# A change to a kernel

A Trainium2 kernel in raw Bass. Each change is traced through the code before it is run; then its result is given, and at the end why.

## The inputs

The reference program's inputs, by name, type and shape:

~~~text
L0_attn_x: float32 [8, 512, 256]
L0_attn_qkv_w: float32 [768, 256]
L0_attn_qkv_b: float32 [768]
L0_attn_w1w: float32 [64, 256]
L0_attn_w2w: float32 [64, 256]
L0_attn_r1w: float32 [64, 256]
L0_attn_r2w: float32 [64, 256]
L0_attn_memv_w: float32 [256, 256]
L0_attn_memv_b: float32 [256]
L0_attn_memg_w: float32 [16, 256]
L0_attn_memg_b: float32 [16]
L0_attn_mem_scale: float32 [16]
L0_attn_iter_mix: float32 []
L0_attn_out_w: float32 [256, 256]
L0_attn_out_b: float32 [256]
L0_attn_decay_logits: float32 [16]
L0_ffn_w1: float32 [4, 256, 1024]
L0_ffn_b1: float32 [4, 1024]
L0_ffn_w2: float32 [4, 1024, 256]
L0_ffn_b2: float32 [4, 256]
L0_ffn_wr: float32 [256, 4]
L0_ffn_br: float32 [4]
~~~

## The kernel

This version passes the check below. Parts that the changes do not touch are left out, as marked.

~~~python
from contextlib import ExitStack
import numpy as np
import concourse.bass as bass
from concourse import mybir
F32, F16, BF16, I32 = mybir.dt.float32, mybir.dt.float16, mybir.dt.bfloat16, mybir.dt.int32
ACT = mybir.ActivationFunctionType
ALU = mybir.AluOpType
AX = mybir.AxisListType
P = 128
B, T, D, H = 8, 512, 256, 16
DH = D // H
KC = D // P
# ... lines 13 to 15 left out
W_SCALE = 64.0
# ... lines 17 to 24 left out
E, F = 4, 1024
N = B * T
HC = F // P
ROWS = 256
TILES = 2 * N // ROWS + E - 1
# ... lines 30 to 43 stand in the diff
UNITS_STORED = (2, 3, 4, 0, 5, 1, 6, 7)
SCALED_BY = {0: "aaaa", 1: "aaaa", 2: "pppp", 3: "pppp", 4: "ppdp", 5: "ppdp", 6: "aapd", 7: "aapd", 8: "dada"}
CHUNK = 1024
CHUNKS = 4
# ... lines 48 to 72 left out
def stages_of_the_tail():
    tail = {
# ... lines 75 to 90 left out
        (16, 0): [("x1_rows", 2)], (16, 1): [("x1_rows", 3)],
# ... lines 92 to 97 stand in the diff
    def __init__(self, k, a, b):
# ... lines 99 to 106 left out
    def value(self):
        return self.k * self.a + self.b
def value(i):
    return i.value() if isinstance(i, Count) else i
class Counter:
    def __init__(self, eng, apart=False):
        self.eng, self.apart, self.k, self.product, self.sums, self.turn = eng, apart, None, {}, [], 0
    def __call__(self, count):
        if isinstance(count, int):
            return count
        eng = self.eng
# ... lines 118 to 137 left out
def attention_and_ffn(nc, x_tok, x_tr, w_proj, qk_bias, v_bias, mem_bias, gate_bias, mem_scale, iter_mix, decay_logits, w_out,
                      out_bias, w_route, b_route, w_1, b_1, w_2, b_2, out):
    ctx = ExitStack()
    with ctx:
        sb = lambda name, shape, dt: ctx.enter_context(nc.sbuf_tensor(name, shape, dt))
        ps = lambda name: ctx.enter_context(nc.psum_tensor(name, [P, 512], F32))
        sem = lambda name: ctx.enter_context(nc.semaphore(name))
        dram = lambda name, shape, dt: nc.dram_tensor(name, shape, dt, kind="Internal").ap()
# ... lines 146 to 148 left out
        slots = dram("slots", (E * REGION, ROW), F32)
        sums = dram("sums", (N + ROWS, D), F32)
        c_rows = dram("c_rows", (E, D), F32)
        def carve(arena, at, shape, dt):
            size = 4 if dt in (F32, I32) else 2
            n = int(np.prod(shape))
            flat = arena[:, at // 4:at // 4 + n * size // 4]
            flat = flat if dt == F32 else flat.bitcast(dt)
            if len(shape) > 1:
                axes = " ".join(f"a{m}" for m in range(len(shape)))
                flat = flat.rearrange(f"p ({axes}) -> p {axes}", **{f"a{m}": shape[m] for m in range(len(shape))})
            return flat, at + n * size
        arena_a = sb("arena_a", [P, 73728 // 4], F32)
        arena_b = sb("arena_b", [P, 59552 // 4], F32)
# ... lines 163 to 167 left out
        decay_t, at = carve(arena_a, at, (H, 2 * P), F32)
        mv_even, at = carve(arena_a, at, (C, D), F32)
        probs, after_probs = carve(arena_b, 0, (10, T), F32)
        w_stage, _ = carve(arena_b, 0, (KC, COL_END), F32)
        w_hi, at = carve(arena_b, after_probs, (KC, COL_END), F16)
        w_lo, at = carve(arena_b, at, (KC, COL_END), F16)
        x_f, at = carve(arena_b, at, (KC, T), F32)
# ... lines 175 to 178 left out
        qk_parts, at = carve(arena_b, at, (4, 2, T), F16)
        before_v_aug = at
        v_aug, at = carve(arena_b, at, (C, H, 32), F32)
        w_ffn, _ = carve(arena_a, 0, (E * CHUNKS * 2 * CHUNK,), F16)
        w_by_expert = w_ffn.rearrange("p (e w) -> p e w", e=E)
        w_raw, _ = carve(arena_a, 2 * 4 * CHUNK, (E * CHUNKS, CHUNK), F32)
        raw_chunks = lambda n, m=1: w_raw[:, n:n + m, :]
        g_hi, g_lo, xt_hi, xt_lo, rows_x, y_out = ([None, None] for _ in range(6))
        at = 0
# ... lines 188 to 190 left out
        g_32, at = carve(arena_b, at, (4, ROWS), F32)
        assert at <= after_probs
        at = after_probs
# ... lines 194 to 198 left out
        base, at = carve(arena_b, at, (E, D), F32)
        b2_all, at = carve(arena_b, at, (E, D), F32)
        c_sum, at = carve(arena_b, at, (D,), F32)
        tau, at = carve(arena_b, at, (TABLE,), F32)
        over, at = carve(arena_b, at, (TABLE,), F32)
        in_expert, at = carve(arena_b, at, (TABLE,), F32)
        tokens_of, at = carve(arena_b, at, (TABLE,), F32)
        rows_to, at = carve(arena_b, at, (TABLE,), F32)
        wrapped, at = carve(arena_b, at, (TABLE,), F32)
        past, at = carve(arena_b, at, (E - 1, TABLE,), F32)
        b1_now, at = carve(arena_b, at, (2, HC,), F32)
        gate_now, at = carve(arena_b, at, (2, 2,), F32)
        gate_part, at = carve(arena_b, at, (3, 2,), F32)
        token_now, at = carve(arena_b, at, (2, 2,), I32)
        ALL_BLOCKS = BLOCKS + KEPT_BLOCKS
        bst_f, at = carve(arena_b, at, (ALL_BLOCKS, 6), F32)
        mean_var_f, at = carve(arena_b, at, (ALL_BLOCKS, 2), F32)
# ... lines 216 to 234 stand in the diff
        mask_st = sb("mask_st", [P, P], BF16)
        mask_ts = sb("mask_ts", [P, T], F32)
        before = sb("before", [P, P], BF16)
# ... lines 238 to 250 left out
        tab_f = sb("tab_f", [P, 4, TABLE], F32)
        tab_i = sb("tab_i", [P, 3, TABLE], I32)
# ... lines 253 to 261 left out
        tile_no = sb("tile_no", [P, TABLE], F32)
        lane = sb("lane", [P, C], F32)
# ... lines 264 to 288 left out
        rows_kept = res_of[0]
# ... lines 290 to 325 left out
        place = sb("place", [P, C, E], F32)
# ... lines 327 to 336 left out
        n_tiles = sb("n_tiles", [P, E], F32)
        count = sb("count", [P, E], F32)
        more = sb("more", [P, E], F32)
        less_tiles = sb("less_tiles", [P, E], F32)
        last_tile = sb("last_tile", [P, 1], F32)
        st_ps = [ps(f"st{n}") for n in range(2)]
        sm_ps = [ps(f"sm{n}") for n in range(3)]
        pv_ps = ps("pv")
        y_ps = [pv_ps, sm_ps[2]]
        ms_ps = [ps(f"ms{n}") for n in range(2)]
# ... lines 347 to 378 left out
        rows_x_in = [sem(f"rows_x_in{n}") for n in range(2)]
        xt_ready, xt_hi_s, xt_lo_s, row_info, u_ready, gelu_done, ghi_done, hid_done = map(sem, (
            "xt_ready", "xt_hi_s", "xt_lo_s", "row_info", "u_ready", "gelu_done", "ghi_done", "hid_done"))
        y_ready, y_read, yg_done, added, b1_set, f_chain = map(sem, ("y_ready", "y_read", "yg_done", "added", "b1_set", "f_chain"))
# ... lines 383 to 387 left out
        kept_chain, kept_set, kept_rows_ready, same_done, kept_moved, kept_y_ready, kept_sum = map(sem, (
            "kept_chain", "kept_set", "kept_rows_ready", "same_done", "kept_moved", "kept_y_ready", "kept_sum"))
# ... lines 390 to 393 left out
        block = ctx.enter_context(nc.Block())
# ... lines 395 to 415 left out
        def tail(mine, t, point):
            for stage, n in tail_stages.get((t, point), ()) if isinstance(t, int) else ():
                if stage in mine:
                    mine[stage](n)
        def ffn_schedule(eng, tile, before_late):
# ... lines 421 to 430 stand in the diff
            return (n + C - 1) % C
        def blocks_for(engine, g):
            return [n for n in range(*GROUPS[g]) if SCALED_BY[n // UNIT][n % UNIT] == engine[0]]
        def done_by(engine, blocks):
            order = [n for g in range(len(GROUPS)) for n in blocks_for(engine, g)]
# ... lines 436 to 442 stand in the diff
            return (st_ps[0], st_ps[1], sm_ps[0], sm_ps[1])[hc % 4]
        maxima_blocks = (((0, 3, 0),), ((1, 3, 0),), ((0, 2, 0), (0, 0, 3 * P)), ((1, 2, 0), (1, 0, 3 * P)), ((0, 1, 0), (1, 1, 2 * P)))
        def later(i, n):
# ... lines 446 to 451 stand in the diff
        def _(sp):
            n_of = Counter(sp, apart=True)
            bc = lambda a, n: bass.AP(tensor=a.tensor, offset=0, ap=[[0, P], [1, n]])
            sp.dma_start(h_tmp[:, 0:1], decay_logits).then_inc(small_in, 16)
            sp.dma_start(alpha[:, 0:1], bc(iter_mix, 1)).then_inc(small_in, 16)
            def load_x(b):
                sp.dma_start(x_f[:, :, :], x_tr[:, bass.ds(value(b), 1), :, :].rearrange("p o k t -> p (o k) t")).then_inc(x_in, 16)
# ... lines 459 to 492 left out
            def rows_to_dram(a):
# ... lines 494 to 496 left out
                for m in range(4):
                    sp.wait_ge(qk_lo, n_of(4 * a + m + 1))
                    rows, order = ((q_rows, (1, 0)), (k_rows, (0, 1)))[m // 2]
# ... lines 500 to 510 left out
            def rows_from_dram(a, par, m):
# ... lines 512 to 518 left out
                for p in range(2):
# ... lines 520 to 522 left out
                    sp.dma_start(q[48:49, js], q_rows[p, 32:33, js]).then_inc(rows_in[m], 16)
# ... lines 524 to 531 stand in the diff
                    sp.wait_ge(order_done, 1)
                    for p in range(E):
                        expert_at.append(sp.value_load(order_i[0:1, p:p + 1], min_val=0, max_val=E - 1))
# ... lines 535 to 593 left out
            def tile(t, par, up, down):
                if up:
                    sp.wait_ge(xt_ready, n_of(t + 1))
                    sp.wait_ge(row_info, n_of(t + 1))
# ... lines 598 to 604 stand in the diff
                sp.wait_ge(scattered, 128 * B)
# ... lines 606 to 610 left out
            for n in range(2):
                sp.wait_ge(rows_x_in[n], 16 * ((TILES + 1 - n) // 2))
            sums_by_block = sums[0:N, :].rearrange("(c p) d -> p c d", p=P)
            out_by_block = out[0:N, :].rearrange("(c p) d -> p c d", p=P)
            sp.wait_ge(added, 32 * FIRST_KEPT)
            for n in (1, 0, 2, 3, 4):
                first, home = homes[n]
                sp.dma_start(home, sums_by_block[:, first:first + home.shape[1], :]).then_inc(fin_in[n], 16)
            for u in UNITS_STORED:
# ... lines 620 to 622 left out
                        sp.wait_ge(scaled, done_by(engine, blocks))
# ... lines 624 to 629 stand in the diff
            pool.memset(ident[:, :], 0.0).then_inc(pool_chain, 1)
# ... lines 631 to 635 left out
            def split_x(b, par):
                pool.wait_ge(xhi_done, n_of(b + 1))
                pool.tensor_tensor(x_lo[par][:, :, 2:], x_f[:, :, :], x_hi[par][:, :, 2:], ALU.subtract).then_inc(xlo_done, 1)
# ... lines 639 to 779 left out
            def tile(t, par, up, down):
                if down and not kept(t - 1):
                    for m in range(2):
                        pool.wait_ge(yg_done, n_of(2 * (t - 1) + m + 1))
                        if m == 0 and later(t, 2):
                            pool.wait_ge(added, n_of(32 * (t - 1)))
                        n_of.stand(t)
                        pool.indirect_dma_start(sums, bass.IndirectOffsetOnAxis(ap=token_now[:, 1 - par, m:m + 1], axis=0),
                                                y_out[1 - par][:, m, :], None, compute_op=ALU.add).then_inc(added, 16)
# ... lines 789 to 794 left out
# ... lines 795 to 832 stand in the diff
# ... lines 833 to 836 left out
            def split_x(a, par):
                act.wait_ge(x_in, n_of(16 * a + 16))
                act.activation(x_hi[par][:, :, 2:], x_f[:, :, :], ACT.Copy).then_inc(xhi_done, 1)
# ... lines 840 to 842 left out
            def weights(n):
# ... lines 844 to 847 left out
                act.activation(w_ffn[:, 2 * CHUNK * n:2 * CHUNK * n + CHUNK], raw_chunks(n)[:, 0, :], ACT.Copy, scale=W_SCALE).then_inc(whi_done, 1)
            def queries(a, m):
# ... lines 850 to 852 left out
                act.activation(qk_parts[:, m, 0, :], ms_ps[m % 2][:, :], ACT.Identity, bias=qk_b[:, m:m + 1]).then_inc(qk_hi, 1)
            def rows_high(t, par):
# ... lines 855 to 861 stand in the diff
# ... lines 862 to 964 left out
            act.activation(gb[:, :], b1_all[:, :, :].rearrange("p e c -> p (e c)"), ACT.Gelu).then_inc(gb_done, 1)
# ... lines 966 to 968 left out
            act.activation(gelu_warm[:, :], gb[:, 0:1], ACT.Gelu)
# ... lines 970 to 984 stand in the diff
# ... lines 985 to 987 left out
            def sums_of(g):
                first, end = GROUPS[g]
# ... lines 990 to 992 left out
                act.wait_ge(square_done, end - first)
                act.activation(sum_f[:, 0, first:end], sum_f[:, 0, first:end], ACT.Copy, scale=-1.0 / D).then_inc(square_done, 1)
            def squares_of(g):
                first, end = GROUPS[g]
# ... lines 997 to 999 left out
            def seed(g):
                first, end = GROUPS[g]
# ... lines 1002 to 1022 left out
        def _(pe):
# ... lines 1024 to 1032 left out
            def rows_of(t, par):
                if not later(t, 1):
                    pe.wait_ge(cs_read, 6 * B - 1)
                pe.wait_ge(rows_x_in[par], n_of(16 * half(t) + 16))
# ... lines 1037 to 1044 stand in the diff
                    reader = [(qk_lo, 4 * i + 3), (qk_lo, 4 * i + 4)]
# ... lines 1046 to 1204 left out
                def expert_of_nothing(_):
# ... lines 1206 to 1208 left out
                    for hc in range(HC):
                        for e in range(E):
                            rows = w2_raw[2 * e + hc // 4][:, hc % 4 // 2, D * (hc % 2):D * (hc % 2) + D]
# ... lines 1212 to 1228 left out
            for kc in range(KC):
                last = pe.matmul(pv_ps[:, 0:D], v_b[:, kc:kc + 1].broadcast_to([P, P]), w_o[:, kc, :], start=kc == 0, stop=kc == KC - 1)
            last.then_inc(bias_ready, 1)
            pe.wait_ge(w_hi_done, 2)
            pe.wait_ge(dve_const, 4)
# ... lines 1234 to 1251 stand in the diff
                    if hc >= 4 or later(t, 1):
                        pe.wait_ge(ghi_done, n_of(HC * t + hc - 3))
# ... lines 1254 to 1270 stand in the diff
                                             start=hc == 0 and m == 0 and n == 0, stop=hc == HC - 1 and n == 2, skip_group_check=True)
# ... lines 1272 to 1276 left out
                if up:
                    pe.wait_ge(xt_lo_s, n_of(t + 1))
# ... lines 1279 to 1285 left out
                    up_expert = bass.ds(pe.snap(expert_regs[1], min_val=0, max_val=E - 1), 1)
# ... lines 1287 to 1308 left out
        def _(dve):
# ... lines 1310 to 1362 left out
            def f(ins):
                links[0] += 1
                ins.then_inc(table_chain, 1)
            def f_wait():
                dve.wait_ge(table_chain, links[0])
# ... lines 1368 to 1403 left out
            def tiles_of(out, rows, more_rows):
                f(dve.tensor_scalar(n_tok, rows, more_rows, None, ALU.add))
                f_wait()
                f(dve.tensor_scalar(n_int, n_tok, ROWS.bit_length() - 1, None, ALU.arith_shift_right))
                f_wait()
                f(dve.tensor_copy(out, n_int))
                f_wait()
            def starts_of(tiles):
                f(dve.memset(starts[:, 0:1], 0.0))
                f(dve.tensor_copy(starts[:, 1:2], tiles[:, 0:1]))
                f_wait()
                for e in range(1, E):
                    f(dve.tensor_tensor(starts[:, e + 1:e + 2], starts[:, e:e + 1], tiles[:, e:e + 1], ALU.add))
                    f_wait()
            def by_position(out, n, first, steps):
                f(dve.tensor_scalar(out, past[:, 0, 0:n], steps[:, 0:1], first, ALU.mult, ALU.add))
                f_wait()
                for e in range(1, E - 1):
                    f(dve.scalar_tensor_tensor(out, past[:, e, 0:n], steps[:, e:e + 1], out, ALU.mult, ALU.add))
                    f_wait()
            def positions(at, n, now):
                for e in range(E - 1):
                    f(dve.tensor_scalar(past[:, e, 0:n], now, starts[:, e + 1:e + 2], None, ALU.is_ge))
                f_wait()
                f(dve.tensor_tensor(tab_f[:, 3, at:at + n], past[:, 0, 0:n], past[:, 1, 0:n], ALU.add))
                f_wait()
                f(dve.tensor_tensor(tab_f[:, 3, at:at + n], tab_f[:, 3, at:at + n], past[:, 2, 0:n], ALU.add))
                f_wait()
# ... lines 1432 to 1442 left out
            def early_table(part):
# ... lines 1444 to 1454 left out
                else:
                    f(dve.tensor_tensor(in_expert[:, 0:n], in_expert[:, 0:n], now, ALU.add))
                    f_wait()
                    f(dve.tensor_scalar(tokens_of[:, 0:n], in_expert[:, 0:n], float(ROWS), float(ROWS), ALU.mult, ALU.add))
                    experts(at, n)
                    f(dve.scalar_tensor_tensor(tab_f[:, 1, at:at + n], tab_f[:, 0, at:at + n], float(REGION), tokens_of[:, 0:n], ALU.mult, ALU.add))
                    f_wait()
# ... lines 1462 to 1468 stand in the diff
                    f_wait()
                    f(dve.scalar_tensor_tensor(early, early, 0.0, full, ALU.max, ALU.min))
# ... lines 1471 to 1502 stand in the diff
                    f_wait()
# ... lines 1504 to 1510 stand in the diff
                tl = [0]
# ... lines 1512 to 1722 left out
            def bias_for(t, par):
                if later(t, 2):
                    dve.wait_ge(ghi_done, n_of(HC * (t - 1)))
                dve.tensor_copy(b1_now[:, par, :].unsqueeze(1), b1_all[:, expert_of(t), :]).then_inc(b1_set, 1)
# ... lines 1727 to 1761 stand in the diff
                                rows_low(t + 1, 1 - par)
# ... lines 1763 to 1768 left out
                        if hc in (3, 7):
# ... lines 1770 to 1776 stand in the diff
                    dve.wait_ge(y_ready, n_of(t))
# ... lines 1778 to 1799 stand in the diff
                    if n >= BLOCKS:
                        dve.wait_ge(kept_sum, (n - BLOCKS) // 2 + 1)
# ... lines 1802 to 1804 left out
            def aggregates(g):
                first, end = GROUPS[g]
# ... lines 1807 to 1812 left out
            def squares_in(g):
                first, end = GROUPS[g]
                dve.wait_ge(square_done, 2 * (end - first) + 1)
                dve.tensor_scalar(rs_f[:, 0, first:end], sum_f[:, 1, first:end], 1.0 / D, LN_EPS, ALU.mult, ALU.add).then_inc(fin_var, 1)
            def deviations(g):
                first, end = GROUPS[g]
# ... lines 1819 to 1878 left out
def kernel(**inputs):
# ... lines 1880 to 1884 left out
    arrays, args = {}, []
# ... lines 1886 to 1892 stand in the diff
~~~

## The check

Each version is built for the chip and then run in the instruction-level simulator with its race detector on. The run must end, and the outputs must be finite and agree with the reference within bounds. A version can fail by a data race, a semaphore race, a deadlock, NaN or inf, wrong values, a read of memory that it has not written, or a refusal by the build. The simulator fills memory that was never written with NaN and refuses most reads of bytes that still belong to an earlier tile.

## Change 1, to the kernel above

~~~diff
--- before.py
+++ after.py
@@ -30,14 +30,16 @@
 TABLE = TILES + 2
 EARLY = (2 * (N - T) - E * (ROWS - 1) + ROWS - 1) // ROWS
 LATE = TABLE - EARLY
-UNROLLED = EARLY - 2
+UNROLLED = EARLY - 3
+HALVES = E - 1
+LATE_FULL = TILES - HALVES - EARLY
 SURE = 2 * (N - 2 * T) // E // ROWS
 REGION = ROWS + N
 ROW = D + 4
 BLOCKS = N // P
-KEPT = 2
-FIRST_KEPT = TILES - KEPT
-KEPT_BLOCKS = KEPT * ROWS // P
+FIRST_KEPT = TILES - HALVES
+KEPT_BLOCKS = HALVES
+KEPT_ROWS = KEPT_BLOCKS * P
 GROUPS = [(8, 16), (16, 24), (0, 8), (24, BLOCKS), (BLOCKS, BLOCKS + KEPT_BLOCKS)]
 SUMMED_BY_ACT, KEPT_GROUP = 2, 4
 UNIT = 4
@@ -92,6 +94,7 @@
         (17, 0): [("logits", 0)], (17, 1): [("gates", 0)],
         (18, 0): [("rank", 0)], (18, 1): [("late_table", 0), ("scatter", 0)],
         (19, 0): [("late_table", 1)], (19, 1): [("late_table", 2)], (20, 0): [("late_table", 3)], (20, 1): [("late_table", 4)],
+        (21, 0): [("late_table", 5)],
     }
     return tail
 class Count:
@@ -216,19 +219,27 @@
         rs_f, at = carve(arena_b, at, (4, ALL_BLOCKS), F32)
         shift_f, at = carve(arena_b, at, (ALL_BLOCKS,), F32)
         sum_f, at = carve(arena_b, at, (2, ALL_BLOCKS), F32)
-        token_kept, at = carve(arena_b, at, (KEPT, ROWS // P), I32)
-        again, at = carve(arena_b, at, (ROWS // P,), F32)
-        first_seen, at = carve(arena_b, at, (KEPT, ROWS // P), F32)
-        from_place, at = carve(arena_b, at, (KEPT, ROWS // P), F32)
-        place_kept, at = carve(arena_b, at, (KEPT, ROWS // P), F32)
-        token_out, at = carve(arena_b, at, (KEPT, ROWS // P), I32)
+        token_kept, at = carve(arena_b, at, (KEPT_BLOCKS,), I32)
+        again, at = carve(arena_b, at, (KEPT_BLOCKS - 1,), F32)
+        first_seen, at = carve(arena_b, at, (KEPT_BLOCKS,), F32)
+        from_place, at = carve(arena_b, at, (KEPT_BLOCKS,), F32)
+        place_kept, at = carve(arena_b, at, (KEPT_BLOCKS,), F32)
+        token_out, at = carve(arena_b, at, (KEPT_BLOCKS,), I32)
+        is_full, at = carve(arena_b, at, (LATE,), F32)
+        full_no, at = carve(arena_b, at, (LATE,), F32)
+        half_no, at = carve(arena_b, at, (LATE,), F32)
+        rows_from, at = carve(arena_b, at, (LATE,), F32)
+        part_of, at = carve(arena_b, at, (LATE,), F32)
+        odd, at = carve(arena_b, at, (E,), F32)
+        starts_odd, at = carve(arena_b, at, (E + 1,), F32)
+        full_end, at = carve(arena_b, at, (2,), F32)
         n_tok, at = carve(arena_b, at, (E,), I32)
         n_int, at = carve(arena_b, at, (E,), I32)
         starts, at = carve(arena_b, at, (E + 1,), F32)
         full, at = carve(arena_b, at, (E,), F32)
         early, at = carve(arena_b, at, (E,), F32)
         assert at <= before_v_aug
-        same, at = carve(arena_a, 4 * E * CHUNKS * CHUNK, (KEPT_BLOCKS, KEPT * ROWS), F32)
+        same, at = carve(arena_a, 4 * E * CHUNKS * CHUNK, (KEPT_BLOCKS, KEPT_ROWS), F32)
         assert at <= 73728
         ident = sb("ident", [P, P], F32)
         ident_b = sb("ident_b", [P, P], BF16)
@@ -421,10 +432,10 @@
             for t in range(UNROLLED):
                 tile(t, t % 2, True, t > 0)
             before_late()
-            with eng.Fori(0, (FIRST_KEPT - UNROLLED) // 2) as k:
+            with eng.Fori(0, (FIRST_KEPT - 2 - UNROLLED) // 2) as k:
                 tile(Count(k, 2, UNROLLED), UNROLLED % 2, True, True)
                 tile(Count(k, 2, UNROLLED + 1), 1 - UNROLLED % 2, True, True)
-            for t in range(FIRST_KEPT, TILES):
+            for t in range(FIRST_KEPT - 2, TILES):
                 tile(t, t % 2, True, True)
             tile(TILES, TILES % 2, False, True)
         def place_of(n):
@@ -436,7 +447,15 @@
             return max([order.index(n) + 1 for n in blocks if n in order], default=0)
         def half(t):
             return t // 2 if isinstance(t, int) else Count(t.k, t.a // 2, t.b // 2)
-        assert UNROLLED % 2 and not (FIRST_KEPT - UNROLLED) % 2 and KEPT == 2
+        assert not (FIRST_KEPT - UNROLLED) % 2
+        def rows_in_tile(t):
+            return P if kept(t) else ROWS
+        def slot_of(t):
+            return 1 if t == TILES - 1 else 0
+        def row_blocks(t):
+            return (slot_of(t),) if kept(t) else (0, 1)
+        def blocks_before(t):
+            return 2 * t if not isinstance(t, int) else 2 * min(t, FIRST_KEPT) + max(t - FIRST_KEPT, 0)
         def ms_bank(i, n):
             return ms_ps[1 if isinstance(i, int) and i == B + 1 else n % 2]
         def u_bank(hc):
@@ -446,6 +465,9 @@
             return (i if isinstance(i, int) else i.b) >= n
         def kept(t):
             return isinstance(t, int) and t >= FIRST_KEPT
+        def kept_column(n):
+            t = FIRST_KEPT + n
+            return rows_x[t % 2][:, slot_of(t), D:D + 1]
         def before_end(i, n):
             return not isinstance(i, int) or i + n < B
         @block.sync
@@ -524,8 +546,10 @@
                     sp.dma_start(k[0:16, js], k_rows[p, 0:16, js]).then_inc(rows_in[m], 16)
                     sp.dma_start(k[16:48, js], k_rows[p, 0:32, js]).then_inc(rows_in[m], 16)
             def load_rows(t, par):
-                first = sp.value_load(tab_i[0:1, 1, bass.ds(value(t), 1)], min_val=0, max_val=E * REGION - ROWS)
-                sp.dma_start(rows_x[par], slots[bass.ds(first, ROWS), :].rearrange("(r p) d -> p r d", p=P)).then_inc(rows_x_in[par], 16)
+                rows = rows_in_tile(t)
+                first = sp.value_load(tab_i[0:1, 1, bass.ds(value(t), 1)], min_val=0, max_val=E * REGION - rows)
+                to = rows_x[par] if rows == ROWS else rows_x[par][:, slot_of(t):slot_of(t) + 1, :]
+                sp.dma_start(to, slots[bass.ds(first, rows), :].rearrange("(r p) d -> p r d", p=P)).then_inc(rows_x_in[par], 16)
             expert_at = []
             def step(i, par, ab, c, t):
                 if isinstance(i, int) and i == B:
@@ -598,7 +622,7 @@
                     if not later(t, SURE - 1) and later(t, SURE - 2):
                         sp.wait_ge(scattered, 128 * (B - 1))
                         sp.wait_ge(table_done, 6)
-                    if not kept(t):
+                    if not isinstance(t, int) or t + 2 < TILES:
                         load_rows(t + 2, par)
                     tail(mine, t, 0)
             def before_late():
@@ -624,6 +648,7 @@
                 first, home = homes[home_of(UNIT * u)]
                 sp.dma_start(out_by_block[:, UNIT * u:UNIT * u + UNIT, :], home[:, UNIT * u - first:UNIT * u - first + UNIT, :]).then_inc(out_s, 16)
             sp.wait_ge(out_s, 16 * len(UNITS_STORED))
+            sp.wait_ge(kept_moved, 32 * KEPT_BLOCKS)
         @block.gpsimd
         def _(pool):
             n_of = Counter(pool)
@@ -795,38 +820,35 @@
             ffn_schedule(pool, tile, before_late)
             def places_of_kept_rows():
                 pool.wait_ge(same_done, KEPT_BLOCKS + 1)
-                pool.tensor_scalar(place_kept[:, :, :], lane[:, :].rearrange("p (k m) -> p k m", k=KEPT), float(N), None, ALU.add).then_inc(kept_chain, 1)
+                pool.tensor_scalar(place_kept[:, :], lane[:, 0:KEPT_BLOCKS], float(N), None, ALU.add).then_inc(kept_chain, 1)
                 pool.tensor_scalar(again[:, :], again[:, :], -1.0, 1.0, ALU.mult, ALU.add).then_inc(kept_chain, 1)
-                for k in range(KEPT):
-                    x = rows_x[(FIRST_KEPT + k) % 2]
-                    pool.tensor_scalar(first_seen[:, k, :], x[:, :, D], float(N), None, ALU.is_lt).then_inc(kept_chain, 1)
-                pool.wait_ge(kept_chain, 4)
-                pool.tensor_tensor(first_seen[:, 1, :], first_seen[:, 1, :], again[:, :], ALU.mult).then_inc(kept_chain, 1)
-                for k in range(KEPT):
-                    x = rows_x[(FIRST_KEPT + k) % 2]
-                    pool.tensor_tensor(from_place[:, k, :], x[:, :, D], place_kept[:, k, :], ALU.subtract).then_inc(kept_chain, 1)
-                pool.wait_ge(kept_chain, 7)
-                pool.tensor_tensor(from_place[:, :, :], from_place[:, :, :], first_seen[:, :, :], ALU.mult).then_inc(kept_chain, 1)
-                pool.wait_ge(kept_chain, 8)
-                pool.tensor_tensor(place_kept[:, :, :], from_place[:, :, :], place_kept[:, :, :], ALU.add).then_inc(kept_chain, 1)
+                for n in range(KEPT_BLOCKS):
+                    pool.tensor_scalar(first_seen[:, n:n + 1], kept_column(n), float(N), None, ALU.is_lt).then_inc(kept_chain, 1)
+                pool.wait_ge(kept_chain, 5)
+                pool.tensor_tensor(first_seen[:, 1:], first_seen[:, 1:], again[:, :], ALU.mult).then_inc(kept_chain, 1)
+                for n in range(KEPT_BLOCKS):
+                    pool.tensor_tensor(from_place[:, n:n + 1], kept_column(n), place_kept[:, n:n + 1], ALU.subtract).then_inc(kept_chain, 1)
                 pool.wait_ge(kept_chain, 9)
-                pool.tensor_copy(token_out[:, :, :], place_kept[:, :, :]).then_inc(kept_chain, 1)
-            pool.wait_ge(kept_set, KEPT)
+                pool.tensor_tensor(from_place[:, :], from_place[:, :], first_seen[:, :], ALU.mult).then_inc(kept_chain, 1)
+                pool.wait_ge(kept_chain, 10)
+                pool.tensor_tensor(place_kept[:, :], from_place[:, :], place_kept[:, :], ALU.add).then_inc(kept_chain, 1)
+                pool.wait_ge(kept_chain, 11)
+                pool.tensor_copy(token_out[:, :], place_kept[:, :]).then_inc(kept_chain, 1)
+            pool.wait_ge(kept_set, KEPT_BLOCKS)
             pool.wait_ge(added, 32 * FIRST_KEPT)
             for n in range(KEPT_BLOCKS):
-                pool.indirect_dma_start(rows_kept[:, n, 0:D], None, sums, bass.IndirectOffsetOnAxis(ap=token_kept[:, n // 2, n % 2:n % 2 + 1], axis=0)).then_inc(kept_moved, 16)
+                pool.indirect_dma_start(rows_kept[:, n, 0:D], None, sums, bass.IndirectOffsetOnAxis(ap=token_kept[:, n:n + 1], axis=0)).then_inc(kept_moved, 16)
             places_of_kept_rows()
             for g in range(len(GROUPS)):
                 for n in blocks_for("pool", g):
                     pool.wait_ge(fin_ready, g + 1)
                     pool.tensor_scalar(fin(n), fin(n), rs_f[:, 1, n:n + 1], shift_f[:, n:n + 1], ALU.mult, ALU.add).then_inc(scaled_pool, 1)
-            pool.wait_ge(kept_chain, 10)
+            pool.wait_ge(kept_chain, 12)
             pool.wait_ge(scaled_act, done_by("act", range(BLOCKS, BLOCKS + KEPT_BLOCKS)))
             pool.wait_ge(scaled_dve, done_by("dve", range(BLOCKS, BLOCKS + KEPT_BLOCKS)))
             pool.wait_ge(out_s, 16 * len(UNITS_STORED))
             for n in range(KEPT_BLOCKS):
-                pool.indirect_dma_start(out, bass.IndirectOffsetOnAxis(ap=token_out[:, n // 2, n % 2:n % 2 + 1], axis=0), rows_kept[:, n, 0:D], None).then_inc(kept_moved, 16)
-            pool.wait_ge(kept_moved, 32 * KEPT_BLOCKS)
+                pool.indirect_dma_start(out, bass.IndirectOffsetOnAxis(ap=token_out[:, n:n + 1], axis=0), rows_kept[:, n, 0:D], None).then_inc(kept_moved, 16)
         @block.scalar
         def _(act):
             n_of = Counter(act)
@@ -855,7 +877,8 @@
                 act.wait_ge(xt_ready, n_of(t + 1))
                 if later(t, 2):
                     act.wait_ge(u_ready, n_of(HC * (t - 1)))
-                act.activation(xt_hi[par], ms_ps[0][:, :].rearrange("p (k t) -> p k t", k=KC), ACT.Copy).then_inc(xt_hi_s, 1)
+                m = rows_in_tile(t)
+                act.activation(xt_hi[par][:, :, 0:m], ms_ps[0][:, :].rearrange("p (k t) -> p k t", k=KC)[:, :, 0:m], ACT.Copy).then_inc(xt_hi_s, 1)
             def step(i, par, ab, c, t):
                 def split_next(_):
                     if later(i, 1):
@@ -970,15 +993,16 @@
             def tile(t, par, up, down):
                 if up:
                     act.wait_ge(b1_set, n_of(t + 1))
+                    rows = rows_in_tile(t)
                     for hc in range(HC):
                         act.wait_ge(u_ready, n_of(HC * t + hc + 1))
                         if hc >= 4 or later(t, 1):
                             act.wait_ge(hid_done, n_of(HC * t + hc - 3))
-                        act.activation(g_32[:, hc % 4, :], u_bank(hc)[:, 0:ROWS], ACT.Gelu, bias=b1_now[:, par, hc:hc + 1],
+                        act.activation(g_32[:, hc % 4, 0:rows], u_bank(hc)[:, 0:rows], ACT.Gelu, bias=b1_now[:, par, hc:hc + 1],
                                        scale=1.0 / W_SCALE).then_inc(gelu_done, 1)
                         if hc == 0 and later(t, 2):
                             act.wait_ge(y_ready, n_of(t - 1))
-                        act.activation(g_hi[par][:, hc, :], u_bank(hc)[:, 0:ROWS], ACT.Gelu, bias=b1_now[:, par, hc:hc + 1],
+                        act.activation(g_hi[par][:, hc, 0:rows], u_bank(hc)[:, 0:rows], ACT.Gelu, bias=b1_now[:, par, hc:hc + 1],
                                        scale=1.0 / W_SCALE).then_inc(ghi_done, 1)
                         if hc == 4 and t != TILES - 1:
                             rows_high(t + 1, 1 - par)
@@ -1037,8 +1061,8 @@
                 if later(t, 1):
                     pe.wait_ge(xt_lo_s, n_of(t))
                 for kc in range(KC):
-                    for m in range(2):
-                        last = pe.transpose(ms_ps[0][:, kc * ROWS + m * P:kc * ROWS + (m + 1) * P], rows_x[par][:, m, kc * P:(kc + 1) * P], ident[:, :])
+                    for m, block in enumerate(row_blocks(t)):
+                        last = pe.transpose(ms_ps[0][:, kc * ROWS + m * P:kc * ROWS + (m + 1) * P], rows_x[par][:, block, kc * P:(kc + 1) * P], ident[:, :])
                 last.then_inc(xt_ready, 1)
             def step(i, par, ab, c, t):
                 if not later(i, 2):
@@ -1234,18 +1258,17 @@
             schedule(pe, step)
             def kept_tokens_to_rows():
                 for n in range(KEPT_BLOCKS):
-                    token_col = rows_x[(FIRST_KEPT + n // 2) % 2][:, n % 2, D:D + 1]
-                    last = pe.matmul(ms_ps[1][:, n * P:(n + 1) * P], token_col.broadcast_to([P, P]), ident[:, :], start=n == 0, stop=n == KEPT_BLOCKS - 1,
+                    last = pe.matmul(ms_ps[1][:, n * P:(n + 1) * P], kept_column(n).broadcast_to([P, P]), ident[:, :], start=n == 0, stop=n == KEPT_BLOCKS - 1,
                                      skip_group_check=True)
                 last.then_inc(kept_rows_ready, 1)
             def kept_sums():
                 pe.wait_ge(same_done, KEPT_BLOCKS)
-                for k in range(KEPT):
-                    pe.wait_ge(yg_done, 2 * (FIRST_KEPT + k + 1))
-                    for n in range(2):
-                        for to in range(KEPT_BLOCKS):
-                            last = pe.matmul(st_ps[to // 2][:, to % 2 * D:(to % 2 + 1) * D], same[:, 2 * k + n, to * P:(to + 1) * P], y_out[(FIRST_KEPT + k) % 2][:, n, :],
-                                             start=k == 0 and n == 0 and to % 2 == 0, stop=k == KEPT - 1 and n == 1, skip_group_check=True)
+                for n in range(KEPT_BLOCKS):
+                    t = FIRST_KEPT + n
+                    pe.wait_ge(yg_done, blocks_before(t + 1))
+                    for to in range(KEPT_BLOCKS):
+                        last = pe.matmul(st_ps[to // 2][:, to % 2 * D:(to % 2 + 1) * D], same[:, n, to * P:(to + 1) * P], y_out[t % 2][:, slot_of(t), :],
+                                         start=n == 0 and to % 2 == 0, stop=n == KEPT_BLOCKS - 1, skip_group_check=True)
                 last.then_inc(kept_y_ready, 1)
             def tile(t, par, up, down):
                 def first_layer(hc):
@@ -1254,17 +1277,17 @@
                     for kc in range(KC):
                         for n, (lo, xs) in enumerate(((0, xt_hi), (0, xt_lo), (1, xt_hi))):
                             at = CHUNK * (2 * kc + lo) + hc * P
-                            last = pe.matmul(u_bank(hc)[:, 0:ROWS], w_by_expert[:, up_expert, at:at + P], xs[par][:, kc, :],
+                            last = pe.matmul(u_bank(hc)[:, 0:rows_in_tile(t)], w_by_expert[:, up_expert, at:at + P], xs[par][:, kc, 0:rows_in_tile(t)],
                                              start=kc == 0 and n == 0, stop=kc == KC - 1 and n == 2)
                     last.then_inc(u_ready, 1)
                 def second_layer(hc):
                     if hc == 0 and not later(t, 2):
                         pe.wait_ge(o_evac, 4 * B)
                     if hc == 0 and later(t, 3):
-                        pe.wait_ge(y_read, n_of(2 * (t - 2)))
+                        pe.wait_ge(y_read, n_of(blocks_before(t - 2)))
                     pe.wait_ge(hid_done, n_of(HC * (t - 1) + hc + 1))
                     at = CHUNK * (2 * (hc // 4) + 4) + D * (hc % 4)
-                    for m in range(2):
+                    for m in range(len(row_blocks(t - 1))):
                         for n, (gs, lo) in enumerate(((g_hi, 0), (g_hi, 1), (g_lo, 0))):
                             last = pe.matmul(y_ps[1 - par][:, m * D:(m + 1) * D], gs[1 - par][:, hc, m * P:(m + 1) * P],
                                              w_by_expert[:, down_expert, at + lo * CHUNK:at + lo * CHUNK + D],
@@ -1462,7 +1485,7 @@
                     table_out(at, n)
             def late_table(part):
                 at, n = EARLY, LATE
-                tiles, change, tau_n = n_tiles[:, :], more[:, 0:E - 1], tau[:, 0:n]
+                place, fulls, change, flags = tile_no[:, 0:n], n_tiles[:, :], more[:, 0:E - 1], past[:, :, 0:n]
                 if part == 0:
                     dve.wait_ge(rank_read, 2 * B)
                     f(dve.tensor_scalar(early, starts[:, 0:E], -1.0, float(EARLY), ALU.mult, ALU.add))
@@ -1471,32 +1494,75 @@
                     counts_by_position()
                     f(dve.scalar_tensor_tensor(less_tiles[:, :], early, -float(ROWS), count[:, :], ALU.mult, ALU.add))
                     f_wait()
-                    tiles_of(tiles, less_tiles[:, :], float(ROWS - 1))
+                    f(dve.tensor_scalar(n_tok, less_tiles[:, :], float(P - 1), None, ALU.add))
+                    f_wait()
+                    f(dve.tensor_scalar(n_int, n_tok, P.bit_length() - 1, None, ALU.arith_shift_right))
+                    f_wait()
+                    f(dve.tensor_copy(odd, n_int))
+                    f(dve.tensor_scalar(n_tok, n_int, 1, None, ALU.arith_shift_right))
+                    f_wait()
+                    f(dve.tensor_copy(fulls, n_tok))
+                    f_wait()
+                    f(dve.scalar_tensor_tensor(odd, fulls, -2.0, odd, ALU.mult, ALU.add))
                 elif part == 1:
-                    starts_of(tiles)
-                    f(dve.tensor_scalar(over[:, 0:n], tile_no[:, 0:n], starts[:, E:E + 1], float(ROWS), ALU.is_ge, ALU.mult))
-                    f(dve.tensor_scalar(last_tile[:, :], starts[:, E:E + 1], -1.0, None, ALU.add))
-                    f_wait()
-                    f(dve.tensor_scalar(tau_n, tile_no[:, 0:n], last_tile[:, :], None, ALU.min))
+                    starts_of(fulls)
+                    f(dve.memset(starts_odd[:, 0:1], 0.0))
+                    f(dve.tensor_copy(starts_odd[:, 1:2], odd[:, 0:1]))
+                    f_wait()
+                    for e in range(1, E):
+                        f(dve.tensor_tensor(starts_odd[:, e + 1:e + 2], starts_odd[:, e:e + 1], odd[:, e:e + 1], ALU.add))
+                        f_wait()
+                    f(dve.scalar_tensor_tensor(full_end[:, 0:1], starts[:, E:E + 1], float(LATE_FULL + 1), starts[:, E:E + 1], ALU.is_ge, ALU.add))
+                    f(dve.tensor_scalar(full_end[:, 1:2], starts[:, E:E + 1], -1.0, None, ALU.add))
                     f_wait()
                 elif part == 2:
-                    positions(at, n, tau_n)
+                    f(dve.tensor_scalar(is_full, place, full_end[:, 0:1], None, ALU.is_lt))
+                    f(dve.tensor_scalar(full_no, place, full_end[:, 1:2], None, ALU.min))
+                    f(dve.tensor_scalar(half_no, place, full_end[:, 0:1], None, ALU.subtract))
+                    f_wait()
+                    for e in range(E - 1):
+                        f(dve.scalar_tensor_tensor(flags[:, e], full_no, starts[:, e + 1:e + 2], is_full, ALU.is_ge, ALU.mult))
+                    f_wait()
+                    for e in range(E - 1):
+                        f(dve.scalar_tensor_tensor(flags[:, e], half_no, starts_odd[:, e + 1:e + 2], flags[:, e], ALU.is_ge, ALU.add))
+                    f(dve.tensor_scalar(over[:, 0:n], half_no, starts_odd[:, E:E + 1], float(ROWS), ALU.is_ge, ALU.mult))
+                    f_wait()
+                    f(dve.tensor_tensor(tab_f[:, 3, at:at + n], flags[:, 0], flags[:, 1], ALU.add))
+                    f_wait()
+                    f(dve.tensor_tensor(tab_f[:, 3, at:at + n], tab_f[:, 3, at:at + n], flags[:, 2], ALU.add))
+                    f_wait()
+                elif part == 3:
+                    f(dve.tensor_tensor(change, starts[:, 2:E + 1], starts[:, 1:E], ALU.subtract))
+                    f_wait()
+                    by_position(in_expert[:, 0:n], n, starts[:, 1:2], change)
+                    f(dve.tensor_tensor(full_no, full_no, in_expert[:, 0:n], ALU.subtract))
+                    f(dve.tensor_tensor(early, early, fulls, ALU.add))
+                    f_wait()
+                    f(dve.tensor_tensor(full_no, full_no, is_full, ALU.mult))
                     f(dve.tensor_tensor(change, early[:, 1:E], early[:, 0:E - 1], ALU.subtract))
                     f_wait()
-                    f(dve.tensor_tensor(change, change, tiles[:, 0:E - 1], ALU.subtract))
-                    f_wait()
                     by_position(in_expert[:, 0:n], n, early[:, 0:1], change)
-                elif part == 3:
-                    f(dve.tensor_tensor(in_expert[:, 0:n], in_expert[:, 0:n], tau_n, ALU.add))
+                    f(dve.tensor_tensor(in_expert[:, 0:n], in_expert[:, 0:n], full_no, ALU.add))
+                    f(dve.scalar_tensor_tensor(part_of, place, float(LATE_FULL + 1), is_full, ALU.is_ge, ALU.mult))
+                    f_wait()
+                    f(dve.tensor_scalar(part_of, part_of, float(P), None, ALU.mult))
+                    f_wait()
+                    f(dve.scalar_tensor_tensor(rows_from, in_expert[:, 0:n], float(ROWS), part_of, ALU.mult, ALU.add))
+                elif part == 4:
+                    f(dve.scalar_tensor_tensor(part_of, place, float(LATE_FULL), is_full, ALU.is_lt, ALU.mult))
                     f(dve.tensor_tensor(change, count[:, 1:E], count[:, 0:E - 1], ALU.subtract))
                     f_wait()
-                    f(dve.tensor_scalar(rows_to[:, 0:n], in_expert[:, 0:n], float(ROWS), float(ROWS), ALU.mult, ALU.add))
+                    f(dve.tensor_scalar(part_of, part_of, float(P), float(P), ALU.mult, ALU.add))
                     by_position(tokens_of[:, 0:n], n, count[:, 0:1], change)
+                    f(dve.tensor_tensor(rows_to[:, 0:n], rows_from, part_of, ALU.add))
+                    f(dve.tensor_scalar(half_no, place, float(LATE_FULL), float(P), ALU.is_ge, ALU.mult))
+                    f_wait()
                     f(dve.tensor_tensor(tokens_of[:, 0:n], tokens_of[:, 0:n], rows_to[:, 0:n], ALU.min))
                     f_wait()
-                    f(dve.tensor_tensor(rows_to[:, 0:n], rows_to[:, 0:n], tokens_of[:, 0:n], ALU.subtract))
-                    f_wait()
-                    f(dve.tensor_tensor(tab_f[:, 2, at:at + n], rows_to[:, 0:n], over[:, 0:n], ALU.add))
+                    f(dve.tensor_tensor(tokens_of[:, 0:n], tokens_of[:, 0:n], half_no, ALU.add))
+                    f(dve.scalar_tensor_tensor(over[:, 0:n], rows_from, float(ROWS), over[:, 0:n], ALU.add, ALU.add))
+                    f_wait()
+                    f(dve.tensor_tensor(tab_f[:, 2, at:at + n], over[:, 0:n], tokens_of[:, 0:n], ALU.subtract))
                 else:
                     experts(at, n)
                     f(dve.scalar_tensor_tensor(tab_f[:, 1, at:at + n], tab_f[:, 0, at:at + n], float(REGION), tokens_of[:, 0:n], ALU.mult, ALU.add))
@@ -1504,7 +1570,8 @@
                     table_out(at, n)
             def rows_low(t, par):
                 dve.wait_ge(xt_hi_s, n_of(t + 1))
-                dve.tensor_tensor(xt_lo[par], ms_ps[0][:, :].rearrange("p (k t) -> p k t", k=KC), xt_hi[par], ALU.subtract).then_inc(xt_lo_s, 1)
+                m = rows_in_tile(t)
+                dve.tensor_tensor(xt_lo[par][:, :, 0:m], ms_ps[0][:, :].rearrange("p (k t) -> p k t", k=KC)[:, :, 0:m], xt_hi[par][:, :, 0:m], ALU.subtract).then_inc(xt_lo_s, 1)
             def step(i, par, ab, c, t):
                 res = res_of[par]
                 NT = 2 * C + 3
@@ -1727,35 +1794,37 @@
             def tile(t, par, up, down):
                 def row_gates():
                     dve.wait_ge(rows_x_in[par], n_of(16 * half(t) + 16))
-                    x, at = rows_x[par], bass.ds(value(t), 1)
+                    first, m = (slot_of(t), 1) if kept(t) else (0, 2)
+                    x, at = rows_x[par][:, first:first + m, :], bass.ds(value(t), 1)
                     if kept(t):
-                        dve.tensor_copy(token_kept[:, t - FIRST_KEPT, :], x[:, :, D]).then_inc(kept_set, 1)
+                        dve.tensor_copy(token_kept[:, t - FIRST_KEPT:t - FIRST_KEPT + 1], x[:, :, D]).then_inc(kept_set, 1)
                     else:
                         if later(t, 2):
                             dve.wait_ge(added, n_of(32 * (t - 1)))
                         dve.tensor_copy(token_now[:, par, :], x[:, :, D]).then_inc(f_chain, 1)
-                    dve.tensor_scalar(gate_part[:, 0, :], x[:, :, D + 3], tab_f[:, 0, at], None, ALU.is_equal).then_inc(f_chain, 1)
-                    dve.tensor_scalar(gate_part[:, 2, :], lane[:, 0:2], tab_f[:, 2, at], None, ALU.is_ge).then_inc(f_chain, 1)
+                    dve.tensor_scalar(gate_part[:, 0, 0:m], x[:, :, D + 3], tab_f[:, 0, at], None, ALU.is_equal).then_inc(f_chain, 1)
+                    dve.tensor_scalar(gate_part[:, 2, 0:m], lane[:, 0:m], tab_f[:, 2, at], None, ALU.is_ge).then_inc(f_chain, 1)
                     dve.wait_ge(f_chain, n_of(links_of(t) + 3))
-                    dve.tensor_tensor(gate_part[:, 1, :], gate_part[:, 0, :], x[:, :, D + 2], ALU.mult).then_inc(f_chain, 1)
+                    dve.tensor_tensor(gate_part[:, 1, 0:m], gate_part[:, 0, 0:m], x[:, :, D + 2], ALU.mult).then_inc(f_chain, 1)
                     dve.wait_ge(f_chain, n_of(links_of(t) + 4))
-                    dve.tensor_tensor(gate_part[:, 1, :], gate_part[:, 1, :], x[:, :, D + 1], ALU.add).then_inc(f_chain, 1)
+                    dve.tensor_tensor(gate_part[:, 1, 0:m], gate_part[:, 1, 0:m], x[:, :, D + 1], ALU.add).then_inc(f_chain, 1)
                     dve.wait_ge(f_chain, n_of(links_of(t) + 5))
-                    dve.tensor_tensor(gate_now[:, par, :], gate_part[:, 1, :], gate_part[:, 2, :], ALU.mult).then_inc(row_info, 1)
+                    dve.tensor_tensor(gate_now[:, par, first:first + m], gate_part[:, 1, 0:m], gate_part[:, 2, 0:m], ALU.mult).then_inc(row_info, 1)
                 def kept_tokens_beside(n):
                     dve.wait_ge(kept_rows_ready, 1)
-                    dve.tensor_scalar(same[:, n, :], ms_ps[1][:, :], rows_x[(FIRST_KEPT + n // 2) % 2][:, n % 2, D:D + 1], None, ALU.is_equal).then_inc(same_done, 1)
+                    dve.tensor_scalar(same[:, n, :], ms_ps[1][:, 0:KEPT_ROWS], kept_column(n), None, ALU.is_equal).then_inc(same_done, 1)
                 if up:
                     for hc in range(HC):
                         if hc == 0 and later(t, 2):
                             dve.wait_ge(y_ready, n_of(t - 1))
                         dve.wait_ge(gelu_done, n_of(HC * t + hc + 1))
                         dve.wait_ge(ghi_done, n_of(HC * t + hc + 1))
-                        dve.tensor_tensor(g_lo[par][:, hc, :], g_32[:, hc % 4, :], g_hi[par][:, hc, :], ALU.subtract).then_inc(hid_done, 1)
+                        rows = rows_in_tile(t)
+                        dve.tensor_tensor(g_lo[par][:, hc, 0:rows], g_32[:, hc % 4, 0:rows], g_hi[par][:, hc, 0:rows], ALU.subtract).then_inc(hid_done, 1)
                         if t == TILES - 1:
                             if hc == 1:
                                 row_gates()
-                            if hc >= 4:
+                            if 4 <= hc < 4 + KEPT_BLOCKS:
                                 kept_tokens_beside(hc - 4)
                         else:
                             if hc == 4:
@@ -1770,7 +1839,8 @@
                             tail(mine, t, hc // 4)
                 if not up:
                     dve.wait_ge(same_done, KEPT_BLOCKS)
-                    dve.tensor_reduce(again[:, :], same[:, 2:4, 0:ROWS], AX.X, ALU.max).then_inc(same_done, 1)
+                    dve.tensor_reduce(again[:, 0:1], same[:, 1, 0:P], AX.X, ALU.max)
+                    dve.tensor_reduce(again[:, 1:2], same[:, 2, 0:2 * P], AX.X, ALU.max).then_inc(same_done, 1)
                     statistics(8, 16)
                     aggregates(0)
                 if down:
@@ -1778,22 +1848,23 @@
                     if not later(t, 2):
                         dve.wait_ge(base_done, 1)
                     if later(t, 3):
-                        dve.wait_ge(added, n_of(32 * (t - 2)))
+                        dve.wait_ge(added, n_of(32 * (t - 2) if not isinstance(t, int) else 32 * min(t - 2, FIRST_KEPT)))
                     expert, y = expert_of(t - 1), y_out[1 - par]
-                    for m in range(2):
-                        dve.scalar_tensor_tensor(y[:, m:m + 1, :], y_ps[1 - par][:, m * D:(m + 1) * D].unsqueeze(1), 1.0 / W_SCALE, base[:, expert, :],
+                    for m, block in enumerate(row_blocks(t - 1)):
+                        dve.scalar_tensor_tensor(y[:, block:block + 1, :], y_ps[1 - par][:, m * D:(m + 1) * D].unsqueeze(1), 1.0 / W_SCALE, base[:, expert, :],
                                                  ALU.mult, ALU.add).then_inc(y_read, 1)
-                    for m in range(2):
-                        dve.wait_ge(y_read, n_of(2 * (t - 1) + m + 1))
+                    for m, block in enumerate(row_blocks(t - 1)):
+                        dve.wait_ge(y_read, n_of(blocks_before(t - 1) + m + 1))
                         if m == 0:
                             dve.wait_ge(row_info, n_of(t))
-                        dve.tensor_scalar(y[:, m, :], y[:, m, :], gate_now[:, 1 - par, m:m + 1], None, ALU.mult).then_inc(yg_done, 1)
+                        dve.tensor_scalar(y[:, block, :], y[:, block, :], gate_now[:, 1 - par, block:block + 1], None, ALU.mult).then_inc(yg_done, 1)
             def kept_rows():
                 dve.wait_ge(kept_moved, 16 * KEPT_BLOCKS)
                 dve.wait_ge(kept_y_ready, 1)
-                for k in range(KEPT):
-                    rows = rows_kept[:, 2 * k:2 * k + 2, 0:D]
-                    dve.tensor_tensor(rows, st_ps[k][:, :].rearrange("p (m d) -> p m d", d=D), rows, ALU.add).then_inc(kept_sum, 1)
+                for k in range(2):
+                    m = min(2, KEPT_BLOCKS - 2 * k)
+                    rows = rows_kept[:, 2 * k:2 * k + m, 0:D]
+                    dve.tensor_tensor(rows, st_ps[k][:, 0:m * D].rearrange("p (m d) -> p m d", d=D), rows, ALU.add).then_inc(kept_sum, 1)
             seen = [0]
             def statistics(first, end):
                 for n in range(first, end):
@@ -1886,7 +1957,7 @@
     for name in _INS:
         arrays[name] = np.ascontiguousarray(laid[name])
         args.append(nc.dram_tensor(name, arrays[name].shape, mybir.dt.from_np(arrays[name].dtype), kind="ExternalInput").ap())
-    args.append(nc.dram_tensor("out", (N + KEPT * ROWS, D), F32, kind="ExternalOutput").ap())
+    args.append(nc.dram_tensor("out", (N + KEPT_ROWS, D), F32, kind="ExternalOutput").ap())
     attention_and_ffn(nc, *args)
     result = run_bass_kernel_spmd(nc, [arrays], core_ids=[0])
     return result.results[0]["out"][0:N].reshape(B, T, D)
~~~

### Trace

1. Hunks in order.
   - Constants: UNROLLED 23 to 22, HALVES 3, LATE_FULL 7, FIRST_KEPT 33 to 32, KEPT_BLOCKS 4 to 3, KEPT_ROWS 384.
   - Tail gains late_table part 5 at (21,0).
   - arena_b: kept arrays reshaped, nine table arrays added. arena_a: `same` becomes (3,384).
   - Schedule: the loop ends two tiles earlier. New helpers: rows_in_tile, slot_of, row_blocks, blocks_before, kept_column.
   - sp: half loads, prefetch condition, kept_moved wait moved here.
   - pool: kept-row chain recounted.
   - act: narrower xt_hi, g_32, g_hi.
   - pe: transposes, both layers, kept matmuls in ms1, st0, st1.
   - dve: late_table rewritten; rows_low, gates, same, again, y and kept_sum changed.
   - Output has N+384 rows.

2. Schedule. TILES=35, TABLE=37, EARLY=25, LATE=12. Unrolled tiles are 0..21. The loop has (32-2-22)//2 = 4 trips, tiles 22..29. Tiles 30..34 are ints, then tile 35 only goes down. Parities 0 and 1 match 22 and 23, and half gives 11+k for both. A Count t calls `load_rows(t + 2)` up to 31, which is not kept, so no kept tile is treated as full inside the loop.

3. Is the late table ready in time? Part 5 runs in tile 21, still an int. The first late entry is 25, loaded by sp in tile 23, after before_late. Rows 22 and 23 are loaded by sp in tiles 20 and 21, so tile 21 needs nothing that sp issues after its table wait. No cycle appears in the printed lines.

4. Do ten late places suffice? Early tiles take 6400 rows and 1792 remain, 14 half blocks. Ceilings over four experts give at most 17. Let F be fulls and O odds, 2F+O in 14..17, O ≤ 4. F=5 needs O=4 (9 places). F=6, O=4 uses 10. F=7, O=3 uses 10. F=8, O=1 needs the eighth full split. `full_end` = F + (F>=8) = 9 makes places 7 and 8 full, both with full_no=7, and place 9 is half 0. All fit.

5. Flags. For full places half_no is negative, so no odd flag rises even when starts_odd is 0. For halves, is_full=0 removes the full flags. The sum is the expert position. Part 3: the first by_position gives the end of the expert's fulls; full_no minus that is a negative offset, zeroed for halves; adding early+fulls gives the absolute tile. Place 8 in the split case adds 128.

6. Thresholds. Full place, full tile: end=min(count, from+256), start offset=end, threshold=from+256-end. Half place: offset=end+128, threshold=from+128-end, which matches rows end-128..end-1. A half in place 6 loads 256 rows with the limit from+128, and earlier rows are gated off. Unused place: 256 more gives at least 384 on a full place and at least 256 on a half place, beyond every lane. The largest half address is 3*REGION+4224 = 4*REGION-128, exactly max_val.

7. Table ordering. The end of part 3 writes rows_from and reads part_of without a wait, then part 4 overwrites part_of. Is that a hazard? It is a write after a read on one VectorE queue, and the `f_chain` waits of `row_gates` in tile 20 stand between the two parts. The reads of rows_from follow f_wait calls inside by_position. In part 4, part_of, half_no, tokens_of and over each have an f_wait before their dependent use. Part 0 leaves odd unwaited, but starts_of waits before it is read.

8. Loads. Tile 32 goes to rows_x[0] block 0, tile 33 to rows_x[1] block 0, tile 34 to rows_x[0] block 1. Load 34 is issued in tile 32 after xt_ready and row_info reach 33, so old tile-30 data is consumed and block 0 is kept intact. Loads total 18 and 17, equal to the final `rows_x_in` waits. kept_column selects exactly these three columns.

9. Half tile data. Transposes of a kept tile fill columns 0..127 and 256..383 of ms0; xt_hi and xt_lo read the same `[:, :, 0:128]`. The first layer, both Gelu writes, g_lo and the second layer m=0 use 128 columns. y_ps columns 0..255 are written and read into the selected block. No unwritten column is read.

10. Counts. y_read and yg_done end at 64+3=67. PE waits `blocks_before(t - 2)`: at t=35 that is 65, tile 32's output, the prior holder of that bank. dve waits added min(33,32)*32=1024 before writing block 1 of y_out[0], last used by tile 30. At t=34 it also waits 1024, covering tile 31. At t=33 it waits 992, covering tile 30. Block 0 of tile 32 survives tile 34.

11. Gates. A kept tile skips the token copy's f_chain increment; links_of is left out, so its formula cannot be checked for three kept tiles. kept_set reaches 3, the pool's wait. gate_now uses the block column on both write and read. lane[:, 0:1] fits a block.

12. Kept matching. ms1 columns 0..383 are written by three matmuls; the start flag only at n=0 clears the bank's bits and the others overwrite, as the skill's PSUM page describes. `same` ends at 65536+4608=70144, below 73728. same_done reaches 3 at hc=6, then 4. Sums: st0 holds destinations 0 and 1, st1 holds 2, each bank with one start. yg waits 65, 66, 67 precede the three sources.

13. `dve.tensor_reduce(again[:, 0:1], ...)` has no increment; only the second reduce has. Can pool see a stale column 0? The strict-FIFO queue, with the next op starting after the pipe empties, makes the second completion follow the first. The skill's stale-read warning concerns a dependent op on the same engine without a wait; here pool waits for a later instruction's completion. This stays the thinnest ordering added.

14. Pool chain: 1+1+3=5, then 6, then 9, 10, 11, 12; every wait matches. Block 1 compares with block 0, block 2 with blocks 0 and 1, so each real token has one writer; the others go to N..N+383, inside out. Gathers bring kept_moved to 48, dve's wait; scatters to 96, sp's wait. Scatter waits on out_s, which sp reaches before its own last wait, so no cycle. kept_sum has two increments, and n=34 waits for 2.

15. sp now loads homes at added 1024, one tile earlier. The homes and lines before that wait are left out; tile buffers were already live beyond the old point, so nothing printed shows a conflict.

16. Space: arena_b grows about 284-20-60=204 bytes. The total cannot be formed from the printed lines.

17. No fault is established. The riskiest access is pool's read of again[:, 0:1], closed by the second reduce's completion on a FIFO engine. Remaining doubt lies in links_of, homes and the space assertion. The forecast is a pass.

Verdict before the run: it passes the check (chance of passing: 72 in 100).

### Result

The version passed the check.

## Why change 1 passed

A near version produced NaN or inf:

~~~text
NonfiniteError: slots has 33280 nan elements, 50%
~~~

From that version to this one:

~~~diff
--- before.py
+++ after.py
@@ -433,8 +433,8 @@
                 tile(t, t % 2, True, t > 0)
             before_late()
-            with eng.Fori(0, (FIRST_KEPT - UNROLLED) // 2) as k:
+            with eng.Fori(0, (FIRST_KEPT - 2 - UNROLLED) // 2) as k:
                 tile(Count(k, 2, UNROLLED), UNROLLED % 2, True, True)
                 tile(Count(k, 2, UNROLLED + 1), 1 - UNROLLED % 2, True, True)
-            for t in range(FIRST_KEPT, TILES):
+            for t in range(FIRST_KEPT - 2, TILES):
                 tile(t, t % 2, True, True)
             tile(TILES, TILES % 2, False, True)
~~~

The kept tiles 32 to 34 are half tiles, and each must be loaded as 128 rows. `rows_in_tile` returns `P` only where `kept(t)` holds, and `kept` requires an int. A `Count` therefore always loads 256 rows, whatever tile it stands for.

The load runs two tiles ahead. In the near version the loop made (32 - 22)//2 = 5 trips over tiles 22 to 31, so the `Count` calls `load_rows(t + 2)` at tiles 30 and 31 fetched tiles 32 and 33 as full ones. A half place has its table address moved `float(P)` further by `half_no`, so its 128 rows end at the last row it needs. A 256-row load runs 128 rows past that, likely past the expert's written rows.

The message fits. 256 rows of D + 4 = 260 values are 66560, and 33280 NaN elements are exactly 128 rows, 50%. It names `slots`, not the load, so the exact tile is likely only.

`with eng.Fori(0, (FIRST_KEPT - 2 - UNROLLED) // 2)` gives 4 trips, tiles 22 to 29, whose loads reach tile 31. Tiles 30 and 31 come from `range(FIRST_KEPT - 2, TILES)` as ints, so tiles 32 and 33 are recognised as kept. The rule comes from the code; the NaN fill of unwritten memory comes from the stated check.

The trace in hindsight. The forecast was right. Step 2 decided it: `load_rows(t + 2)` under a `Count` reaches 29 + 2 = 31, so no kept tile is loaded as full. Step 17 nevertheless named pool's read of `again[:, 0:1]` as the riskiest access.

Step 13 is false in "with the next op starting after the pipe empties": the Trainium skill's VectorE page says a next op that is not held starts earlier, and by its model the second reduce, with the same start quadrants, is not held. Its strict-FIFO ground remains.

Step 1 miscounts: the diff adds eight table arrays to arena_b (`is_full`, `full_no`, `half_no`, `rows_from`, `part_of`, `odd`, `starts_odd`, `full_end`), not nine. The 284 bytes in step 16 are right for these eight. Step 1's "two tiles earlier" holds only relative to `FIRST_KEPT`: the last tile of the loop moves from 32 to 29.

Steps 11, 15 and 16 rested on left-out lines: `links_of`, the homes and the arena total. The pass settles them for the build and the simulator. For the chip, the ordering in step 13 is not run.

To carry over. When the last tiles get a new shape chosen by an int-only test such as `kept(t)`, check that the dynamic loop ends early enough for its prefetch distance, here two tiles, so that no `Count` call loads one of them.
